# A change to a kernel

A Trainium2 kernel in raw Bass. Each change is traced through the code before it is run; then its result is given, and at the end why.

## The inputs

The reference program's inputs, by name, type and shape:

~~~text
x: float32 [625, 1024]
src: int32 [20000]
dst: int32 [20000]
edge_type_8: int32 [20000]
L0_gnn_W: float32 [1024, 1024]
L0_gnn_a: float32 [1, 2048]
L1_gnn_weight: float32 [8, 1024, 1024]
L1_gnn_root: float32 [1024, 1024]
L1_gnn_bias: float32 [1024]
L1_gnn_w_gate: float32 [2048, 1024]
L1_gnn_b_gate: float32 [1024]
~~~

## The kernel

This version passes the check below. Parts that the changes do not touch are left out, as marked.

~~~python
import concourse.bass as bass
from concourse import mybir
from contextlib import ExitStack
def gat_rgcn_kernel(nc, dst_cols, src_cols, type_cols, dst_units, xT, x, weights, a, bias, b_gate, counts_dram, out):
    f32 = mybir.dt.float32
    f32r = mybir.dt.float32r
    bf16 = mybir.dt.bfloat16
    f16 = mybir.dt.float16
    i32 = mybir.dt.int32
    i16 = mybir.dt.int16
    ALU = mybir.AluOpType
    ACT = mybir.ActivationFunctionType
    X = mybir.AxisListType.X
    ds = bass.ds
    N, D = x.shape
    P = 128
    KT = D // P
    NT = -(-N // P)
    NP = NT * P
    H2 = D // 2
    R = counts_dram.shape[0]
    EPS = 1e-5
    SLOPE = 0.1
    FLT_MAX = 3.4028234e38
    TILES = dst_cols.shape[1]
    BODY = 5
    SLOT = [0, 1, 2, 0, 3]
    SLOTS = 1 + max(SLOT)
    SLOT_BEFORE = [max(b for b in range(2 * BODY) if b < s + BODY and SLOT[b % BODY] == SLOT[s]) % BODY for s in range(BODY)]
    ALL_TILES = -(-TILES // BODY) * BODY
    SUB = 2
    UNITS = dst_units.shape[0]
    WIN = P // R
    WINDOWS = NP // WIN
    PER = P // WIN
    CODES = NT * R
    SPLIT = NP // 2
    NE = N + N % 2
    NCOL = [(0, 320), (320, NE - 320)]
    PART_A = H2 // P
    RING = 4
    STEPS = R + 1
    ITEMS = 1 + 2 * KT
    GB = 3
    SUMS = 2 * KT
    def rows(t):
        return P if t < NT - 1 else N - P * (NT - 1)
    C_dram = nc.dram_tensor("C_dram", (R, NT, P, NP), f32, kind="Internal").ap()
    ctx = ExitStack()
    with ctx:
        def sem(name):
            return ctx.enter_context(nc.semaphore(name))
        def sb(name, shape, dt, where=ctx):
            return where.enter_context(nc.sbuf_tensor(name, shape, dt))
        M_hi = [sb("M_hi0", [P, KT, NP], f32r)]
        M_lo = [sb("M_lo0", [P, KT, NP], f32r)]
        w_raw = [sb(f"w_raw{b}", [P, H2], f32) for b in range(RING)]
        w_hi = [sb(f"w_hi{b}", [P, H2], f32r) for b in range(RING)]
        w_lo = [sb(f"w_lo{b}", [P, H2], f32r) for b in range(RING)]
        ident_r = sb("ident", [P, P], f32r)
        ones_r = sb("ones_r", [P, P], f32r)
        eps_col = sb("eps_col", [P, 1], f32)
        alr = sb("alr", [P, 2 * NT], f32)
        rowsum = sb("rowsum", [P, NT], f32)
        mv = sb("mv", [P, NT, 2], f32)
        scale = [sb(f"scale{b}", [P, NT], f32) for b in range(2)]
        rstd = sb("rstd", [P, NT], f32)
        stats = sb("stats", [P, NT, 2, 6], f32)
        dots = sb("dots", [P, 4 * NT], f32)
        key = sb("key", [P, ALL_TILES], f32)
        table = sb("table", [P, NP], f16)
        ident = ident_r[:, :].bitcast(f32)
        ones = ones_r[:, :].bitcast(f32)
        with ExitStack() as first:
            xT_raw = sb("xT_raw", [P, KT, N], f32, first)
            iota_i = sb("iota_i", [P, NP], i32, first)
        M1 = sb("M1", [P, 2, KT, NP], f32r)
        M_lo.append(M1[:, 0, :, :])
        M_hi.append(M1[:, 1, :, :])
        h_parts = M1[:, :, :, :].rearrange("p s a b -> p s (a b)").rearrange("p s (l t n) -> p (s l) t n", l=2, t=NT)
        def h_part(low, half, t, p=P):
            return h_parts[0:p, 2 * half + low, t, :]
# ... lines 83 to 104 left out
                reach = sb("reach", [WINDOWS, 2, SUB * UNITS], f32, setup)
            att16 = sb("att16", [P, NT, NP], i16, early)
            hot = sb("hot", [P, SLOTS * NP], bf16, early)
            with ExitStack() as dotting:
                a_bc = sb("a_bc", [P, 2 * D], f32, dotting)
            al_bc = sb("al_bc", [P, NP], f32, early)
            tmp = [sb(f"tmp{b}", [P, NP], f32, early) for b in range(2)]
            diag = tmp[0]
        with ExitStack() as late:
            x1_hi = sb("x1_hi", [P, NT, D], f32r, late)
            x1_lo = sb("x1_lo", [P, NT, D], f32r, late)
            u = sb("u", [P, NT, D], f32, late)
            z = sb("z", [P, NT, D], f32, late)
            with ExitStack() as elu:
                gt = [sb(f"gt{b}", [P, D], f32, elu) for b in range(2)]
                et = [sb(f"et{b}", [P, D], f32, elu) for b in range(2)]
            with ExitStack() as agg:
                C_hi = sb("C_hi", [P, NT, NP], f32r, agg)
            xf = sb("xf", [P, NT, D], f32, late)
        g_parts = [m[:, :, :].rearrange("p a b -> p (a b)") for m in (M_hi[0], M_lo[0])]
        def last_w(low, k):
            return g_parts[low][:, k * H2:(k + 1) * H2]
        ps = ctx.enter_context(nc.psum_tensor("ps", [P, 8 * H2], f32))
        def bank(b, p=P, c0=0, c=H2):
            return ps[0:p, b * H2 + c0:b * H2 + c0 + c]
        def pair(b, p=P):
            return ps[0:p, 2 * b * H2:2 * (b + 1) * H2]
        def xw_bank(t):
            return t if t < NT - 1 else 7
        SUM_BANK = 7
        def turn_bank(j, part):
            return 6 if (j, part) == (NT - 1, 1) else 4
        def turn_blocks(part):
            return (0, PART_A) if part == 0 else (PART_A, NT)
        def hp_pair(t):
            return t % 4
        def x1T_pair(t):
            return 1 + t % 3
# ... lines 143 to 148 left out
        raw_here = [sem(f"raw_here{b}") for b in range(RING)]
        w_hi_done = sem("w_hi_done")
        w_lo_done = sem("w_lo_done")
        w_used = sem("w_used")
        pool_consts = sem("pool_consts")
        dve_step = sem("dve_step")
# ... lines 155 to 170 left out
        u_ready = sem("u_ready")
        u_drained = sem("u_drained")
# ... lines 173 to 197 left out
        g_ready = sem("g_ready")
        g_drained = sem("g_drained")
        scale_ready = sem("scale_ready")
        sum_hi_done = sem("sum_hi_done")
        uT_ready = sem("uT_ready")
        uT_hi_done = sem("uT_hi_done")
        uT_lo_done = sem("uT_lo_done")
        tanh_done = sem("tanh_done")
        xf_done = sem("xf_done")
        d_done = sem("d_done")
        var_done = sem("var_done")
        std2_done = sem("std2_done")
        y2_done = sem("y2_done")
        out_done = sem("out_done")
        SEG_Z = 2
        SEG_U = 4
        SEG_G = SEG_U + 2 * STEPS
        def chunk_rows(n, k):
            block = n // 2 if n < SEG_Z else STEPS + 2 if n < SEG_U else n // 2 - 1
            return block * D + k * P, (n % 2) * H2
        def used_before(n):
            return n * (KT - 1)
        def filled(n):
            return n * NT + NT
        def last_bank(t):
            return 5 + t if t < GB else t - GB
        EARLY = 2 * NT
        ALL = KT * NT
        SPREAD = 18
        def items(w):
            lo, hi = [EARLY + (ALL - EARLY) * v // SPREAD for v in (w, w + 1)] if w < SPREAD else (ALL, ALL)
            return [divmod(i, NT) for i in range(lo, hi)]
        SPLIT_AT = {RING: 0, RING + 1: 1, RING + 2: 3, RING + 3: 6}
        DRAIN_FROM = SPREAD - 2
        AL_W = DRAIN_FROM + NT
        E_W = [AL_W + 2, AL_W + 4, AL_W + 8, AL_W + 10, AL_W + 14]
        def mult_w(j):
            return max(E_W[j] + 3, PER * j + 13)
        def hp_w(j, t):
            return min(mult_w(j) + 3 + t, WINDOWS - 1)
        PE_ENGINE, DVE_ENGINE = mybir.EngineType.PE, mybir.EngineType.DVE
        def window_range(engine, w):
            why = "a count of tiles of the edge list, worked out above"
            _, lo_hi = nc.values_load_multi_w_load_instructions(
                lohi_row[0:1, w, :], engines=(engine,), min_val=0, max_val=ALL_TILES - BODY + 1, skip_runtime_bounds_check_because=why)
            return lo_hi
        block = ctx.enter_context(nc.Block())
        @block.sync
        def _(sp):
            def load_chunk(n, k, at=None, first=False):
                if not first:
                    sp.wait_ge(w_lo_done, 8 * n + k - RING + 1)
                r0, c0 = at or chunk_rows(n, k)
                sp.dma_start(w_raw[k % RING][:, :], weights[ds(r0, P), c0:c0 + H2]).then_inc(raw_here[k % RING], 16)
            def load_ahead(n, last=False):
                for k in range(KT):
                    if k < KT - RING:
                        load_chunk(n, k + RING)
                    elif not last:
                        load_chunk(n + 1, k + RING - KT)
            def flush(j):
                sp.wait_ge(window_copied, PER * (j + 1) + 1)
                for m in range(NT):
                    sp.dma_start(C_dram[:, m, :, j * P:(j + 1) * P].rearrange("r p n -> p r n"),
                                 Cst[j % 2][:, m, :, :].bitcast(f32)).then_inc(flushed[j], 16)
            def load_counts(i):
                sp.dma_start(C_hi[:, :, :].bitcast(f32), C_dram[ds(i, 1), :, :, :].rearrange("o m p n -> p (o m) n"))\
                  .then_inc(c_here, 16)
            sp.dma_start(units_i[:, :], dst_units).then_inc(edges_here, 16)
            sp.dma_start(ints[:, 0, :], dst_cols).then_inc(edges_here, 16)
            sp.dma_start(ints[:, 1, :], src_cols).then_inc(edges_here, 16)
            sp.dma_start(ints[:, 2, :], type_cols).then_inc(edges_here, 16)
            for k in range(KT):
                if k < RING:
                    load_chunk(0, k, first=True)
                sp.dma_start(xT_raw[:, k, :], xT[k * P:(k + 1) * P, :]).then_inc(xT_here[k], 16)
            sp.dma_start(a_bc[:, :], a[0, :].partition_broadcast(P)).then_inc(a_here, 16)
            load_ahead(0)
            load_ahead(1)
            for j in range(NT - 1):
                flush(j)
            for j in range(NT - 1):
                sp.wait_ge(flushed[j], 16 * NT)
            sp.wait_ge(turned, 2 * (NT - 1))
            for t in range(NT):
                even = P if t < NT - 1 else rows(t) // 16 * 16
                sp.dma_start(u[0:even, t, :], x[t * P:t * P + even, :]).then_inc(x_here[t], 16)
                if even < rows(t):
                    sp.dma_start(u[even:rows(t), t, :], x[t * P + even:N, :]).then_inc(x_here[t], 16)
            flush(NT - 1)
            sp.wait_ge(y_done, NT)
            sp.wait_ge(flushed[NT - 1], 16 * NT)
            load_counts(0)
            sp.wait_ge(turned, 2 * NT)
            for t in range(NT):
                sp.dma_start(z[:, t, :], b_gate.partition_broadcast(P)).then_inc(z_here, 16)
            load_ahead(SEG_Z)
            sp.wait_ge(x1T_ready, NT)
            sp.wait_ge(x1_lo_done, NT)
            for t in range(NT):
                sp.dma_start(u[:, t, :], bias.partition_broadcast(P)).then_inc(u_here, 16)
            load_ahead(SEG_Z + 1)
            def step_loads(i, last):
                for h in range(2):
                    n = 2 * i + SEG_U + h
                    for k in range(KT - RING):
                        load_chunk(n, k + RING, at=((i + 1) * D + (k + RING) * P, h * H2))
                    for k in range(RING):
                        load_chunk(n + 1, k, at=((i + 1 + h) * D + k * P, (1 - h) * H2))
                if not last:
                    sp.wait_ge(g_ready, ITEMS * (i + 1))
                    load_counts(i + 1)
            with sp.Fori(0, R // 2 - 1) as j:
                for s in range(2):
                    step_loads(2 * j + s, False)
            step_loads(R - 2, False)
            step_loads(R - 1, True)
            for n in range(SEG_U + 2 * R, SEG_G + 2):
                load_ahead(n, last=n == SEG_G + 1)
            for t in range(NT - 1):
                sp.wait_ge(y2_done, t + 1)
                sp.dma_start(out[t * P:(t + 1) * P, :], u[:, t, :]).then_inc(out_done, 16)
            sp.wait_ge(y2_done, NT)
            even = rows(NT - 1) // 16 * 16
            for r0, r1 in ((0, even), (even, rows(NT - 1))):
                sp.dma_start(out[P * (NT - 1) + r0:P * (NT - 1) + r1, :], u[r0:r1, NT - 1, :]).then_inc(out_done, 16)
            sp.wait_ge(out_done, 16 * (NT + 1))
        @block.gpsimd
        def _(pool):
            pool.iota(iota_i[:, :], pattern=[[1, CODES], [P // 2, WIN]], base=0, channel_multiplier=0).then_inc(pool_consts, 1)
            pool.iota(part_col[:, :], pattern=[[0, 1]], base=0, channel_multiplier=1,
                      allow_small_or_imprecise_dtypes=True).then_inc(pool_consts, 1)
            pool.iota(iota_s[:, :], pattern=[[1, P]], base=0, channel_multiplier=0,
                      allow_small_or_imprecise_dtypes=True).then_inc(pool_consts, 1)
            pool.iota(iota_up[:, :, :], pattern=[[1, SUB], [SUB, UNITS]], base=1, channel_multiplier=0,
                      allow_small_or_imprecise_dtypes=True).then_inc(pool_consts, 1)
            pool.iota(iota_down[:, :, :], pattern=[[-1, SUB], [-SUB, UNITS]], base=1000, channel_multiplier=0,
                      allow_small_or_imprecise_dtypes=True).then_inc(pool_consts, 1)
            pool.iota(iota_body[:, :], pattern=[[BODY, ALL_TILES // BODY]], base=0, channel_multiplier=0,
                      allow_small_or_imprecise_dtypes=True).then_inc(pool_consts, 1)
            def split_chunk(n, k):
                pool.wait_ge(w_hi_done, 8 * n + k + 1)
                pool.tensor_tensor(w_lo[k % RING][:, :], w_raw[k % RING][:, :], w_hi[k % RING][:, :].bitcast(f32),
                                   ALU.subtract).then_inc(w_lo_done, 1)
            def last_chunk(k):
                pool.wait_ge(w_hi_done, 8 * (SEG_G + 1) + k + 1)
                pool.tensor_tensor(last_w(1, k), w_raw[k % RING][:, :], last_w(0, k).bitcast(f32),
                                   ALU.subtract).then_inc(w_lo_done, 1)
            def minus_x(t):
                r = slice(0, rows(t))
                pool.wait_ge(tanh_done, t + 1)
                pool.wait_ge(xf_done, t + 1)
                pool.tensor_tensor(u[r, t, :], u[r, t, :], xf[r, t, :], ALU.subtract).then_inc(d_done, 1)
            def split_ahead(n, last=False):
                for k in range(KT):
                    if k < KT - RING:
                        split_chunk(n, k + RING)
                    elif not last:
                        split_chunk(n + 1, k + RING - KT)
            pool.wait_ge(window_counted, WINDOWS)
            for k in range(RING):
                split_chunk(SEG_Z, k)
            for t in range(NT):
                pool.wait_ge(x1_hi_done, t + 1)
                pool.tensor_tensor(x1_lo[0:rows(t), t, :], u[0:rows(t), t, :], x1_hi[0:rows(t), t, :].bitcast(f32),
                                   ALU.subtract).then_inc(x1_lo_done, 1)
            split_ahead(SEG_Z)
            split_ahead(SEG_Z + 1)
            with pool.Fori(0, R // 2) as j:
                for half in range(4):
                    split_ahead(4 * j + SEG_U + half)
            split_ahead(SEG_U + 2 * R)
            pool.wait_ge(g_drained, ITEMS + ITEMS * R)
            for k in range(KT):
                split_chunk(SEG_U + 2 * R + 1 + (k + RING) // KT, (k + RING) % KT)
                if k < NT:
                    r = slice(0, rows(k))
                    pool.tensor_tensor(xf[r, k, :], x1_hi[r, k, :].bitcast(f32), x1_lo[r, k, :].bitcast(f32), ALU.add)\
                        .then_inc(xf_done, 1)
            for k in range(KT):
                if k < RING:
                    split_chunk(SEG_G, k + RING)
                else:
                    last_chunk(k - RING)
                if k >= KT - NT:
                    minus_x(k - KT + NT)
            for k in range(RING, KT):
                last_chunk(k)
        @block.scalar
        def _(act):
            act.sem_inc(window_copied, 1)
            def split_chunk(n, k, first=False):
                act.wait_ge(raw_here[k % RING], 32 * n + 16 * (k // RING) + 16)
                if not first:
                    m, j = (n, k - RING) if k >= RING else (n - 1, k + KT - RING)
                    if j == KT - 1:
                        act.wait_ge(u_ready, filled(m))
                    else:
                        act.wait_ge(w_used, used_before(m) + j + 1)
                nc.scalar.copy(w_hi[k % RING][:, :], w_raw[k % RING][:, :]).then_inc(w_hi_done, 1)
            def split_ahead(n, last=False):
                for k in range(KT):
                    if k < KT - RING:
                        split_chunk(n, k + RING)
                    elif not last:
                        split_chunk(n + 1, k + RING - KT)
            for k in range(KT):
                if k < RING:
                    split_chunk(0, k, first=True)
                act.wait_ge(xT_here[k], 16)
                nc.scalar.copy(M_hi[0][:, k, 0:N], xT_raw[:, k, :]).then_inc(xT_hi_done, 1)
            for k in range(RING):
                split_chunk(0, k + RING)
            def copy_h(half, t):
                act.wait_ge(u_ready, NT * half + t + 1)
                nc.scalar.copy(h_part(0, half, t, rows(t)), bank(xw_bank(t), rows(t))).then_inc(h_hi_done, 1)
            for t in range(NT):
                copy_h(0, t)
            for k in range(RING):
                split_chunk(1, k)
            def copy_window(w):
                j, v = divmod(w, PER)
                act.wait_ge(window_counted, w + 1)
                if v == 0 and j >= 2:
                    act.wait_ge(flushed[j - 2], 16 * NT)
                    act.wait_ge(turned, 2 * (j - 1))
                nc.scalar.copy(Cst[j % 2][:, :, :, v * WIN:(v + 1) * WIN].rearrange("p m r d -> p (m r) d")
                               .rearrange("p (b q) d -> p b q d", b=2),
                               ps[:, 5 * H2:7 * H2].rearrange("p (b n) -> p b n", b=2)[:, :, 0:SPLIT]
                               .rearrange("p b (q d) -> p b q d", d=WIN)).then_inc(window_copied, 1)
            def copy_turned(j, part):
                m0, m1 = turn_blocks(part)
                act.wait_ge(turned, 2 * j + part + 1)
                nc.scalar.copy(att16[:, j, m0 * P:m1 * P], bank(turn_bank(j, part), c=(m1 - m0) * P)).then_inc(turned_read, 1)
            def add_ar(j):
                act.wait_ge(al_copied, 1)
                if j >= 2:
                    act.wait_ge(attT_lo_done, j - 1)
                nc.scalar.activation(tmp[j % 2][:, :], al_bc[:, :], ACT.Identity, bias=alr[:, NT + j:NT + j + 1])\
                  .then_inc(sum_done, 1)
            def exp_e(j):
                act.wait_ge(leaky_done, j + 1)
                nc.scalar.activation(tmp[j % 2][:, :], tmp[j % 2][:, :], ACT.Exp, scale=-1.0).then_inc(exp_done, 1)
            def att_high(j):
                act.wait_ge(att_done, j + 1)
                nc.scalar.copy(M_hi[0][:, j, :], tmp[j % 2][:, :]).then_inc(attT_hi_done, 1)
            for w in range(WINDOWS):
# ... lines 445 to 472 left out
            def exp_relu(t):
                act.wait_ge(hp_ready, t + 1)
                if t == 0:
                    act.wait_ge(rowsum_done, 1)
                if t >= 2:
                    act.wait_ge(y_done, t - 1)
                s = rowsum[0:rows(t), t:t + 1]
                nc.scalar.activation(et[t % 2][0:rows(t), :], pair(hp_pair(t), rows(t)), ACT.Exp, scale=s).then_inc(elu_exp, 1)
                nc.scalar.activation(gt[t % 2][0:rows(t), :], pair(hp_pair(t), rows(t)), ACT.Relu, scale=s).then_inc(hp_read, 1)
            def std(t0, t1):
                act.wait_ge(y_done, t1)
                nc.scalar.activation(rstd[:, t0:t1], mv[:, t0:t1, 1], ACT.Sqrt, bias=eps_col[:, :]).then_inc(std_done, 1)
            def x1T_high(t):
                act.wait_ge(x1T_ready, t + 1)
                nc.scalar.copy(M_hi[0][:, :, t * P:t * P + rows(t)],
                               pair(x1T_pair(t)).rearrange("p (k n) -> p k n", k=KT)[:, :, 0:rows(t)]).then_inc(x1T_hi_done, 1)
# ... lines 489 to 499 left out
            for t in range(NT):
                nc.scalar.copy(x1_hi[0:rows(t), t, :], u[0:rows(t), t, :]).then_inc(x1_hi_done, 1)
            split_ahead(SEG_Z)
            split_ahead(SEG_Z + 1)
            def sums_high(i, odd, half):
                for e in range(half * SUMS // 2, (half + 1) * SUMS // 2):
                    c0, cn = NCOL[e % 2]
                    act.wait_ge(g_ready, ITEMS * i + e + 2)
                    nc.scalar.copy(M_hi[1 - odd][:, e // 2, c0:c0 + cn], bank(5 + (e + 1) % GB, c=cn)).then_inc(sum_hi_done, 1)
            def step_work(i, odd):
                for half in range(2):
                    split_ahead(2 * i + SEG_U + half)
                    sums_high(i, odd, half)
            with act.Fori(0, R // 2) as j:
                for s in range(2):
                    step_work(2 * j + s, s)
            def last_chunk(k):
                act.wait_ge(raw_here[k % RING], 32 * (SEG_G + 1) + 16 * (k // RING) + 16)
                if k == 0:
                    act.wait_ge(u_ready, filled(SEG_G - 1))
                nc.scalar.copy(last_w(0, k), w_raw[k % RING][:, :]).then_inc(w_hi_done, 1)
            def turned_u(t, kh):
                act.wait_ge(uT_ready, kh * NT + t + 1)
                nc.scalar.copy(M_hi[1][:, 4 * kh:4 * kh + 4, t * P:t * P + rows(t)],
                               bank(5 + (kh * NT + t) % GB).rearrange("p (k n) -> p k n", k=4)[:, :, 0:rows(t)])\
                  .then_inc(uT_hi_done, 1)
            split_ahead(SEG_U + 2 * R)
            for kh in range(2):
                n = SEG_G - 1 + kh
                split_chunk(n, RING)
                for t in range(GB):
                    turned_u(t, kh)
                split_chunk(n, RING + 1)
                for t in range(GB, NT):
                    turned_u(t, kh)
                for k in range(RING + 2, KT):
                    split_chunk(n, k)
                if kh == 0:
                    for k in range(RING):
                        split_chunk(n + 1, k)
            for k in range(KT):
                last_chunk(k)
                if k < NT:
                    act.wait_ge(uT_lo_done, 2 * NT)
                    nc.scalar.activation(u[0:rows(k), k, :], u[0:rows(k), k, :], ACT.Tanh).then_inc(tanh_done, 1)
            for t in range(NT):
                act.wait_ge(var_done, t + 1)
                nc.scalar.activation(rstd[0:rows(t), t:t + 1], mv[0:rows(t), t, 1:2], ACT.Sqrt,
                                     bias=eps_col[0:rows(t), :]).then_inc(std2_done, 1)
        @block.vector
        def _(dve):
            steps = [0]
            def step(ins):
                steps[0] += 1
                ins.then_inc(dve_step, 1)
                dve.wait_ge(dve_step, steps[0])
            v = nc.vector
            dve.sem_inc(u_drained, NT)
# ... lines 558 to 597 left out
            step(v.tensor_scalar(lohi[:, 5:6], lohi[:, 5:6], float(BODY), float(1 - BODY), ALU.mult, ALU.add))
            v.tensor_tensor(lohi[:, 7:8], lohi[:, 5:6], lohi[:, 6:7], ALU.add).then_inc(lohi_done, 1)
            def split_low(n, k):
                dve.wait_ge(w_hi_done, 8 * n + k + 1)
                v.tensor_tensor(w_lo[k % RING][:, :], w_raw[k % RING][:, :], w_hi[k % RING][:, :].bitcast(f32),
                                ALU.subtract).then_inc(w_lo_done, 1)
            def one_hots(t0, t1):
                n = t1 - t0
                v.tensor_tensor(oh_s[:, t0 * P:t1 * P].rearrange("p (t s) -> p t s", s=P),
                                iota_s[:, :].unsqueeze(1).broadcast_to([P, n, P]),
                                src_h[:, t0:t1].unsqueeze(2).broadcast_to([P, n, P]), ALU.is_equal).then_inc(oh_done, 1)
# ... lines 609 to 637 left out
            def leaky(j):
                dve.wait_ge(sum_done, j + 1)
                v.scalar_tensor_tensor(tmp[j % 2][:, :], tmp[j % 2][:, :], SLOPE, tmp[j % 2][:, :], ALU.mult, ALU.max)\
                 .then_inc(leaky_done, 1)
            def att_mult(j):
                dve.wait_ge(exp_done, j + 1)
                dve.wait_ge(turned_read, 2 * j + 2)
                v.scalar_tensor_tensor(tmp[j % 2][:, :], tmp[j % 2][:, :], FLT_MAX, att16[:, j, :], ALU.min, ALU.mult)\
                 .then_inc(att_done, 1)
            def att_low(j):
                dve.wait_ge(attT_hi_done, j + 1)
                v.tensor_tensor(M_lo[0][:, j, :], tmp[j % 2][:, :], M_hi[0][:, j, :].bitcast(f32), ALU.subtract)\
                 .then_inc(attT_lo_done, 1)
# ... lines 651 to 699 left out
            def normalize(t0, t1, batch):
                dve.wait_ge(std_done, batch)
                step(v.reciprocal(rstd[:, t0:t1], rstd[:, t0:t1]))
                for t in range(t0, t1):
                    r = slice(0, rows(t))
                    v.tensor_scalar(u[r, t, :], u[r, t, :], mv[r, t, 0:1], rstd[r, t:t + 1], ALU.subtract, ALU.mult)\
                     .then_inc(x1_done, 1)
            def x1T_low(t):
                dve.wait_ge(x1T_hi_done, t + 1)
                v.tensor_tensor(M_lo[0][:, :, t * P:t * P + rows(t)],
                                pair(x1T_pair(t)).rearrange("p (k n) -> p k n", k=KT)[:, :, 0:rows(t)],
                                M_hi[0][:, :, t * P:t * P + rows(t)].bitcast(f32), ALU.subtract).then_inc(x1T_lo_done, 1)
# ... lines 712 to 723 left out
            for half in range(2):
                for t in range(NT):
                    r, c = slice(0, rows(t)), slice(half * H2, (half + 1) * H2)
                    dve.wait_ge(u_ready, NT * (SEG_Z + half) + t + 1)
                    v.tensor_tensor(z[r, t, c], bank(t, rows(t)), z[r, t, c], ALU.add).then_inc(u_drained, 1)
            dve.wait_ge(u_here, 16 * NT)
            def add_u(i, odd, half, t):
                r = slice(0, rows(t))
                if t == 0 and half == 0 and not (isinstance(i, int) and i == 0):
                    dve.wait_ge(scale_ready, i + 1)
                dve.wait_ge(u_ready, 2 * NT * i + NT * (SEG_U + half) + t + 1)
                v.scalar_tensor_tensor(u[r, t, half * H2:(half + 1) * H2], bank(t, rows(t)), scale[odd][r, t:t + 1],
                                       u[r, t, half * H2:(half + 1) * H2], ALU.mult, ALU.add).then_inc(u_drained, 1)
            def invert(i, odd):
                dve.wait_ge(g_ready, ITEMS * i + 1)
                v.tensor_scalar(scale[1 - odd][:, :], bank(5, c=2 * NT).rearrange("p (t c) -> p t c", c=2)[:, :, 0],
                                1.0, None, ALU.max).then_inc(g_drained, 1)
                dve.wait_ge(g_drained, ITEMS * (i + 1) + 1)
                v.reciprocal(scale[1 - odd][:, :], scale[1 - odd][:, :]).then_inc(scale_ready, 1)
            def sum_low(i, odd, e):
                c0, cn = NCOL[e % 2]
                dve.wait_ge(sum_hi_done, SUMS * i + e + 1)
                v.tensor_tensor(M_lo[1 - odd][:, e // 2, c0:c0 + cn], bank(5 + (e + 1) % GB, c=cn),
                                M_hi[1 - odd][:, e // 2, c0:c0 + cn].bitcast(f32), ALU.subtract).then_inc(g_drained, 1)
            def step_work(i, odd):
                for half in range(2):
                    add_u(i, odd, half, 0)
                    if half == 0:
                        invert(i, odd)
                    for n in range(SUMS // 2):
                        sum_low(i, odd, half * SUMS // 2 + n)
                        if n < NT - 1:
                            add_u(i, odd, half, n + 1)
# ... lines 757 to 760 left out
            for half in range(2):
                for t in range(NT):
                    add_u(R, 0, half, t)
                for t in range(NT):
                    it = half * NT + t
                    dve.wait_ge(uT_hi_done, it + 1)
                    v.tensor_tensor(M_lo[1][:, 4 * half:4 * half + 4, t * P:t * P + rows(t)],
                                    bank(5 + it % GB).rearrange("p (k n) -> p k n", k=4)[:, :, 0:rows(t)],
                                    M_hi[1][:, 4 * half:4 * half + 4, t * P:t * P + rows(t)].bitcast(f32), ALU.subtract)\
                        .then_inc(uT_lo_done, 1)
            def gate(t, half, from_bank):
                r, c = slice(0, rows(t)), slice(half * H2, (half + 1) * H2)
                dve.wait_ge(u_ready, NT * (SEG_G + half) + t + 1)
                v.tensor_tensor(z[r, t, c], bank(from_bank, rows(t)), z[r, t, c], ALU.add).then_inc(u_drained, 1)
                dve.wait_ge(u_drained, NT * (SEG_G + half) + t + 1 + NT)
                dve.wait_ge(d_done, t + 1)
                step(v.tensor_tensor(z[r, t, c], z[r, t, c], u[r, t, c], ALU.mult))
                step(v.scalar_tensor_tensor(u[r, t, c], xf[r, t, c], 2.0, z[r, t, c], ALU.mult, ALU.add))
                step(v.bn_stats(stats[r, t, half, :], u[r, t, c]))
            for t in range(NT):
                gate(t, 0, t)
            for t in range(NT):
                r = slice(0, rows(t))
                gate(t, 1, last_bank(t))
                v.bn_aggr(mv[r, t, :], stats[r, t, :, :]).then_inc(var_done, 1)
                dve.wait_ge(std2_done, t + 1)
                step(v.reciprocal(rstd[r, t:t + 1], rstd[r, t:t + 1]))
                v.tensor_scalar(u[r, t, :], u[r, t, :], mv[r, t, 0:1], rstd[r, t:t + 1], ALU.subtract, ALU.mult)\
                    .then_inc(y2_done, 1)
        @block.tensor
        def _(pe):
            mm = nc.tensor.matmul
            for s in range(BODY):
                if SLOT_BEFORE[s] >= s:
                    pe.sem_inc(counted[SLOT_BEFORE[s]], 1)
            pe.wait_ge(units_diag_done, 1)
            for c in range(2):
                last = mm(ps[0:WINDOWS, (4 + c) * H2:(4 + c) * H2 + SUB * UNITS], ones[0:UNITS, 0:WINDOWS],
# ... lines 799 to 805 left out
            def product_item(k, t, lhs_hi, lhs_lo, opens, closes_, to=None):
                c = slice(t * P, t * P + rows(t))
                o = bank(t if to is None else to, rows(t))
                mm(o, lhs_hi[:, k, c], w_hi[k % RING][:, :], start=opens, stop=False)
                mm(o, lhs_lo[:, k, c], w_hi[k % RING][:, :], start=False, stop=False)
                last = mm(o, lhs_hi[:, k, c], w_lo[k % RING][:, :], start=False, stop=closes_)
                if closes_:
                    last.then_inc(u_ready, 1)
                elif t == NT - 1:
                    last.then_inc(w_used, 1)
            def xw_item(half, k, t):
                if t == 0:
                    pe.wait_ge(w_lo_done, 8 * half + k + 1)
                    if half == 0:
                        pe.wait_ge(xT_lo_done, k + 1)
                if k == 0:
                    pe.wait_ge(u_drained, NT * half + t + 1)
                product_item(k, t, M_hi[0], M_lo[0], k == 0, k == KT - 1, to=xw_bank(t))
            for i in range(ALL):
# ... lines 825 to 838 left out
            def att_h(t, d, half):
                c, k = slice(t * P, t * P + rows(t)), slice(0, rows(d))
                o = bank(2 * hp_pair(t) + half, rows(t))
                mm(o, M_hi[0][k, d, c], h_parts[k, 2 * half, d, :], start=d == 0, stop=False)
                mm(o, M_lo[0][k, d, c], h_parts[k, 2 * half, d, :], start=False, stop=False)
                return mm(o, M_hi[0][k, d, c], h_parts[k, 2 * half + 1, d, :], start=False, stop=d == NT - 1)
            def row_sums(d):
                k = slice(0, rows(d))
                for t in range(NT):
                    for m, att in enumerate((M_hi[0], M_lo[0])):
                        last = mm(bank(SUM_BANK, c0=2 * t, c=2), att[k, d, t * P:(t + 1) * P], ones_r[k, 0:2],
                                  start=d == 0 and t == 0 and m == 0, stop=d == NT - 1, skip_group_check=True)
                if d == NT - 1:
                    last.then_inc(sums_ready, 1)
# ... lines 853 to 896 left out
            E = NT - 1
# ... lines 898 to 927 left out
            def product(n, lhs_hi, lhs_lo, before, open_=True, close=True, sums_before=None):
                for k in range(KT):
                    pe.wait_ge(w_lo_done, 8 * n + k + 1)
                    if sums_before is not None:
                        pe.wait_ge(g_drained, sums_before + 1 + 2 * (k + 1))
                    for t in range(NT):
                        if k == 0 and open_ and before is not None:
                            pe.wait_ge(u_drained, before + t + 1)
                        product_item(k, t, lhs_hi, lhs_lo, open_ and k == 0, close and k == KT - 1)
# ... lines 937 to 949 left out
            def aggregate(i, half):
# ... lines 951 to 958 left out
                for e in range(half * SUMS // 2, (half + 1) * SUMS // 2):
# ... lines 960 to 962 left out
                    if e + 1 >= GB:
                        pe.wait_ge(g_drained, ITEMS * (i + 1) + e + 2 - GB)
                    for m in range(NT):
                        r = slice(0, rows(m))
# ... lines 967 to 969 left out
            def step_work(i, odd):
                for half in range(2):
                    n = 2 * i + SEG_U + half
                    product(n, M_hi[odd], M_lo[odd], 2 * NT * i + NT * (SEG_U + half),
                            sums_before=ITEMS * i if half == 0 else None)
                    aggregate(i, half)
            with pe.Fori(0, R // 2) as j:
                for s in range(2):
                    step_work(2 * j + s, s)
            def turn_u(t, kh):
                it = kh * NT + t
                pe.wait_ge(u_drained, NT * (SEG_G - 2 + kh) + t + 1 + NT)
                if it >= GB:
                    pe.wait_ge(uT_lo_done, it - GB + 1)
                for k in range(4):
                    last = nc.tensor.transpose(bank(5 + it % GB, c0=k * P, c=rows(t)),
# ... lines 986 to 990 left out
            for kh, m in ((0, 0), (1, 1)):
                n = SEG_G - 1 + kh
                for k in range(KT):
                    pe.wait_ge(w_lo_done, 8 * n + k + 1)
                    if kh == 1 and k % 4 == 0:
                        pe.wait_ge(uT_lo_done, NT + NT * (k // 4))
                    for t in range(NT):
                        if k == 0:
                            pe.wait_ge(u_drained, NT * n + t + 1)
                        product_item(k, t, M_hi[m], M_lo[m], k == 0, k == KT - 1)
                    if k < 2:
                        for t in range(GB) if k == 0 else range(GB, NT):
                            turn_u(t, kh)
            for t in range(NT):
                if t >= GB:
                    pe.wait_ge(u_drained, NT * SEG_G + t - GB + 1 + NT)
                c, o = slice(t * P, t * P + rows(t)), bank(last_bank(t), rows(t))
                for k in range(KT):
                    if t == 0:
                        pe.wait_ge(w_lo_done, 8 * (SEG_G + 1) + k + 1)
                    mm(o, M_hi[1][:, k, c], last_w(0, k), start=k == 0, stop=False)
                    mm(o, M_lo[1][:, k, c], last_w(0, k), start=False, stop=False)
                    last = mm(o, M_hi[1][:, k, c], last_w(1, k), start=False, stop=k == KT - 1)
                last.then_inc(u_ready, 1)
def kernel(**inputs):
    import numpy as np
    import concourse.bacc as bacc
    from concourse import mybir
    from concourse.bass_utils import run_bass_kernel_spmd
    x = np.ascontiguousarray(inputs["x"])
    n, d = x.shape
    relations = inputs["L1_gnn_weight"].shape[0]
    edges = inputs["dst"].shape[0]
    tiles = 2 * -(-edges // 256)
    far = 1 << 20
    def padded(v, fill):
        row = np.full((tiles * 128,), fill, np.int32)
        row[:edges] = v
        return row
    dst = padded(inputs["dst"], far)
    w_gate = np.asarray(inputs["L1_gnn_w_gate"])
    arrays = {
        "dst_cols": np.ascontiguousarray(dst.reshape(tiles, 128).T),
        "src_cols": np.ascontiguousarray(padded(inputs["src"], 0).reshape(tiles, 128).T),
        "type_cols": np.ascontiguousarray(padded(inputs["edge_type_8"], 0).reshape(tiles, 128).T),
        "dst_units": dst.reshape(tiles // 2, 256),
        "xT": np.ascontiguousarray(x.T),
        "x": x,
        "weights": np.concatenate([np.asarray(inputs["L0_gnn_W"]), np.asarray(inputs["L1_gnn_root"]),
                                   np.asarray(inputs["L1_gnn_weight"]).reshape(relations * d, d), w_gate]),
        "a": np.ascontiguousarray(inputs["L0_gnn_a"]),
        "bias": np.ascontiguousarray(inputs["L1_gnn_bias"]),
        "b_gate": np.ascontiguousarray(inputs["L1_gnn_b_gate"]),
    }
    nc = bacc.Bacc("TRN2", target_bir_lowering=False, num_devices=1)
    args = [nc.dram_tensor(name, v.shape, mybir.dt.from_np(v.dtype), kind="ExternalInput").ap() for name, v in arrays.items()]
    counts = nc.dram_tensor("counts_dram", (relations, -(-n // 128), 128, 128 * -(-n // 128)), mybir.dt.int16, kind="Internal").ap()
    out = nc.dram_tensor("out", (n, d), mybir.dt.float32, kind="ExternalOutput").ap()
    gat_rgcn_kernel(nc, *args, counts, out)
    return run_bass_kernel_spmd(nc, [arrays], core_ids=[0]).results[0]["out"]
~~~

## The check

Each version is built for the chip and then run in the instruction-level simulator with its race detector on. The run must end, and the outputs must be finite and agree with the reference within bounds. A version can fail by a data race, a semaphore race, a deadlock, NaN or inf, wrong values, a read of memory that it has not written, or a refusal by the build. The simulator fills memory that was never written with NaN and refuses most reads of bytes that still belong to an earlier tile.

## Change 1, to the kernel above

~~~diff
--- before.py
+++ after.py
@@ -66,6 +66,9 @@
         scale = [sb(f"scale{b}", [P, NT], f32) for b in range(2)]
         rstd = sb("rstd", [P, NT], f32)
         stats = sb("stats", [P, NT, 2, 6], f32)
+        h_sum = sb("h_sum", [P, NT, 2], f32)
+        h_sq = sb("h_sq", [P, NT], f32)
+        h_neg_mean = sb("h_neg_mean", [P, NT], f32)
         dots = sb("dots", [P, 4 * NT], f32)
         key = sb("key", [P, ALL_TILES], f32)
         table = sb("table", [P, NP], f16)
@@ -111,19 +114,24 @@
             tmp = [sb(f"tmp{b}", [P, NP], f32, early) for b in range(2)]
             diag = tmp[0]
         with ExitStack() as late:
-            x1_hi = sb("x1_hi", [P, NT, D], f32r, late)
-            x1_lo = sb("x1_lo", [P, NT, D], f32r, late)
-            u = sb("u", [P, NT, D], f32, late)
-            z = sb("z", [P, NT, D], f32, late)
+            with ExitStack() as agg:
+                C_hi = sb("C_hi", [P, NT, NP], f32r, agg)
+                space = sb("space", [P, NT * (D - NP)], f32, agg)
+                x1_lo = sb("x1_lo", [P, NT, D], f32r, agg)
             with ExitStack() as elu:
                 gt = [sb(f"gt{b}", [P, D], f32, elu) for b in range(2)]
                 et = [sb(f"et{b}", [P, D], f32, elu) for b in range(2)]
-            with ExitStack() as agg:
-                C_hi = sb("C_hi", [P, NT, NP], f32r, agg)
             xf = sb("xf", [P, NT, D], f32, late)
+            last_raw = [sb(f"last_raw{k}", [P, H2], f32, late) for k in range(RING)]
+            space2 = sb("space2", [P, NT * D - RING * H2], f32, late)
+            u = sb("u", [P, NT, D], f32, late)
+            z = sb("z", [P, NT, D], f32, late)
+            x1_hi = sb("x1_hi", [P, NT, D], f32r, late)
         g_parts = [m[:, :, :].rearrange("p a b -> p (a b)") for m in (M_hi[0], M_lo[0])]
         def last_w(low, k):
             return g_parts[low][:, k * H2:(k + 1) * H2]
+        def raw_of_last(k):
+            return (last_raw[k] if k < RING else w_raw[k % RING])[:, :]
         ps = ctx.enter_context(nc.psum_tensor("ps", [P, 8 * H2], f32))
         def bank(b, p=P, c0=0, c=H2):
             return ps[0:p, b * H2 + c0:b * H2 + c0 + c]
@@ -204,7 +212,11 @@
         uT_lo_done = sem("uT_lo_done")
         tanh_done = sem("tanh_done")
         xf_done = sem("xf_done")
-        d_done = sem("d_done")
+        last_here = [sem(f"last_here{k}") for k in range(KT)]
+        last_hi_done = sem("last_hi_done")
+        last_lo_done = sem("last_lo_done")
+        h_mean_done = sem("h_mean_done")
+        h_sq_done = sem("h_sq_done")
         var_done = sem("var_done")
         std2_done = sem("std2_done")
         y2_done = sem("y2_done")
@@ -222,6 +234,7 @@
         def last_bank(t):
             return 5 + t if t < GB else t - GB
         EARLY = 2 * NT
+        Q = H2 // 2
         ALL = KT * NT
         SPREAD = 18
         def items(w):
@@ -312,8 +325,14 @@
                     step_loads(2 * j + s, False)
             step_loads(R - 2, False)
             step_loads(R - 1, True)
-            for n in range(SEG_U + 2 * R, SEG_G + 2):
-                load_ahead(n, last=n == SEG_G + 1)
+            for n in range(SEG_U + 2 * R, SEG_G + 1):
+                load_ahead(n, last=n == SEG_G)
+            sp.wait_ge(xf_done, NT)
+            for k in range(KT):
+                if k >= RING:
+                    sp.wait_ge(w_lo_done, 8 * SEG_G + k + 1)
+                r0, c0 = chunk_rows(SEG_G + 1, k)
+                sp.dma_start(raw_of_last(k), weights[ds(r0, P), c0:c0 + H2]).then_inc(last_here[k], 16)
             for t in range(NT - 1):
                 sp.wait_ge(y2_done, t + 1)
                 sp.dma_start(out[t * P:(t + 1) * P, :], u[:, t, :]).then_inc(out_done, 16)
@@ -340,14 +359,9 @@
                 pool.tensor_tensor(w_lo[k % RING][:, :], w_raw[k % RING][:, :], w_hi[k % RING][:, :].bitcast(f32),
                                    ALU.subtract).then_inc(w_lo_done, 1)
             def last_chunk(k):
-                pool.wait_ge(w_hi_done, 8 * (SEG_G + 1) + k + 1)
-                pool.tensor_tensor(last_w(1, k), w_raw[k % RING][:, :], last_w(0, k).bitcast(f32),
-                                   ALU.subtract).then_inc(w_lo_done, 1)
-            def minus_x(t):
-                r = slice(0, rows(t))
-                pool.wait_ge(tanh_done, t + 1)
-                pool.wait_ge(xf_done, t + 1)
-                pool.tensor_tensor(u[r, t, :], u[r, t, :], xf[r, t, :], ALU.subtract).then_inc(d_done, 1)
+                pool.wait_ge(last_hi_done, k + 1)
+                pool.tensor_tensor(last_w(1, k), raw_of_last(k), last_w(0, k).bitcast(f32),
+                                   ALU.subtract).then_inc(last_lo_done, 1)
             def split_ahead(n, last=False):
                 for k in range(KT):
                     if k < KT - RING:
@@ -374,14 +388,15 @@
                     r = slice(0, rows(k))
                     pool.tensor_tensor(xf[r, k, :], x1_hi[r, k, :].bitcast(f32), x1_lo[r, k, :].bitcast(f32), ALU.add)\
                         .then_inc(xf_done, 1)
-            for k in range(KT):
-                if k < RING:
-                    split_chunk(SEG_G, k + RING)
-                else:
-                    last_chunk(k - RING)
-                if k >= KT - NT:
-                    minus_x(k - KT + NT)
-            for k in range(RING, KT):
+            split_chunk(SEG_G, RING)
+            last_chunk(0)
+            split_chunk(SEG_G, RING + 1)
+            last_chunk(1)
+            split_chunk(SEG_G, RING + 2)
+            last_chunk(2)
+            last_chunk(3)
+            split_chunk(SEG_G, RING + 3)
+            for k in range(4, KT):
                 last_chunk(k)
         @block.scalar
         def _(act):
@@ -514,38 +529,58 @@
                 for s in range(2):
                     step_work(2 * j + s, s)
             def last_chunk(k):
-                act.wait_ge(raw_here[k % RING], 32 * (SEG_G + 1) + 16 * (k // RING) + 16)
+                act.wait_ge(last_here[k], 16)
                 if k == 0:
                     act.wait_ge(u_ready, filled(SEG_G - 1))
-                nc.scalar.copy(last_w(0, k), w_raw[k % RING][:, :]).then_inc(w_hi_done, 1)
+                nc.scalar.copy(last_w(0, k), raw_of_last(k)).then_inc(last_hi_done, 1)
+            def tanh(t):
+                nc.scalar.activation(u[0:rows(t), t, :], u[0:rows(t), t, :], ACT.Tanh).then_inc(tanh_done, 1)
             def turned_u(t, kh):
                 act.wait_ge(uT_ready, kh * NT + t + 1)
                 nc.scalar.copy(M_hi[1][:, 4 * kh:4 * kh + 4, t * P:t * P + rows(t)],
                                bank(5 + (kh * NT + t) % GB).rearrange("p (k n) -> p k n", k=4)[:, :, 0:rows(t)])\
                   .then_inc(uT_hi_done, 1)
             split_ahead(SEG_U + 2 * R)
-            for kh in range(2):
-                n = SEG_G - 1 + kh
-                split_chunk(n, RING)
-                for t in range(GB):
-                    turned_u(t, kh)
-                split_chunk(n, RING + 1)
-                for t in range(GB, NT):
-                    turned_u(t, kh)
-                for k in range(RING + 2, KT):
-                    split_chunk(n, k)
-                if kh == 0:
-                    for k in range(RING):
-                        split_chunk(n + 1, k)
-            for k in range(KT):
+            split_chunk(SEG_G - 1, RING)
+            for t in range(GB):
+                turned_u(t, 0)
+            split_chunk(SEG_G - 1, RING + 1)
+            for t in range(GB, NT):
+                turned_u(t, 0)
+            for k in range(RING + 2, KT):
+                split_chunk(SEG_G - 1, k)
+            for k in range(RING + 1):
+                split_chunk(SEG_G, k)
+            for t in range(GB):
+                turned_u(t, 1)
+            last_chunk(0)
+            split_chunk(SEG_G, RING + 1)
+            for t in range(GB, NT):
+                turned_u(t, 1)
+            last_chunk(1)
+            tanh(0)
+            tanh(1)
+            split_chunk(SEG_G, RING + 2)
+            last_chunk(2)
+            tanh(2)
+            last_chunk(3)
+            tanh(3)
+            split_chunk(SEG_G, RING + 3)
+            last_chunk(4)
+            tanh(4)
+            for k in range(5, KT):
                 last_chunk(k)
-                if k < NT:
-                    act.wait_ge(uT_lo_done, 2 * NT)
-                    nc.scalar.activation(u[0:rows(k), k, :], u[0:rows(k), k, :], ACT.Tanh).then_inc(tanh_done, 1)
-            for t in range(NT):
-                act.wait_ge(var_done, t + 1)
-                nc.scalar.activation(rstd[0:rows(t), t:t + 1], mv[0:rows(t), t, 1:2], ACT.Sqrt,
-                                     bias=eps_col[0:rows(t), :]).then_inc(std2_done, 1)
+            for t in range(NT - 1):
+                r = slice(0, rows(t))
+                act.wait_ge(h_mean_done, t + 1)
+                nc.scalar.activation(z[r, t, :], u[r, t, :], ACT.Square, bias=h_neg_mean[r, t:t + 1],
+                                     accum_out=h_sq[r, t:t + 1]).then_inc(h_sq_done, 1)
+                act.wait_ge(h_sq_done, t + 1)
+                nc.scalar.activation(rstd[r, t:t + 1], h_sq[r, t:t + 1], ACT.Sqrt, bias=eps_col[r, :], scale=1.0 / D)\
+                  .then_inc(std2_done, 1)
+            r = slice(0, rows(NT - 1))
+            act.wait_ge(var_done, 1)
+            nc.scalar.activation(rstd[r, NT - 1:NT], mv[r, NT - 1, 1:2], ACT.Sqrt, bias=eps_col[r, :]).then_inc(std2_done, 1)
         @block.vector
         def _(dve):
             steps = [0]
@@ -768,25 +803,52 @@
                                     bank(5 + it % GB).rearrange("p (k n) -> p k n", k=4)[:, :, 0:rows(t)],
                                     M_hi[1][:, 4 * half:4 * half + 4, t * P:t * P + rows(t)].bitcast(f32), ALU.subtract)\
                         .then_inc(uT_lo_done, 1)
+            def gate_rest(t):
+                r = slice(0, rows(t))
+                dve.wait_ge(tanh_done, t + 1)
+                dve.wait_ge(xf_done, t + 1)
+                step(v.tensor_tensor(u[r, t, :], u[r, t, :], xf[r, t, :], ALU.subtract))
+                step(v.tensor_tensor(z[r, t, :], z[r, t, :], u[r, t, :], ALU.mult))
+                step(v.scalar_tensor_tensor(z[r, t, :], xf[r, t, :], 2.0, z[r, t, :], ALU.mult, ALU.add))
             def gate(t, half, from_bank):
                 r, c = slice(0, rows(t)), slice(half * H2, (half + 1) * H2)
                 dve.wait_ge(u_ready, NT * (SEG_G + half) + t + 1)
-                v.tensor_tensor(z[r, t, c], bank(from_bank, rows(t)), z[r, t, c], ALU.add).then_inc(u_drained, 1)
+                v.tensor_tensor(u[r, t, c], bank(from_bank, rows(t)), u[r, t, c], ALU.mult).then_inc(u_drained, 1)
                 dve.wait_ge(u_drained, NT * (SEG_G + half) + t + 1 + NT)
-                dve.wait_ge(d_done, t + 1)
-                step(v.tensor_tensor(z[r, t, c], z[r, t, c], u[r, t, c], ALU.mult))
-                step(v.scalar_tensor_tensor(u[r, t, c], xf[r, t, c], 2.0, z[r, t, c], ALU.mult, ALU.add))
-                step(v.bn_stats(stats[r, t, half, :], u[r, t, c]))
+                step(v.scalar_tensor_tensor(u[r, t, c], u[r, t, c], 1.0, z[r, t, c], ALU.mult, ALU.add,
+                                            accum_out=h_sum[r, t, half:half + 1]))
+            quarters = stats[:, 0:2, :, :].rearrange("p a b s -> p (a b) s")
+            def gate_quarter(q, from_bank, from_col):
+                t = NT - 1
+                r, c = slice(0, rows(t)), slice(q * Q, (q + 1) * Q)
+                at = NT * SEG_G + NT if q < 2 else NT * SEG_G + 2 * NT + q - 2
+                dve.wait_ge(u_ready, at)
+                step(v.tensor_tensor(u[r, t, c], bank(from_bank, rows(t), c0=from_col, c=Q), u[r, t, c], ALU.mult))
+                step(v.tensor_tensor(u[r, t, c], u[r, t, c], z[r, t, c], ALU.add))
+                step(v.bn_stats(quarters[r, q, :], u[r, t, c]))
+            def normalized(t, mean, op):
+                r = slice(0, rows(t))
+                dve.wait_ge(std2_done, t + 1)
+                step(v.reciprocal(rstd[r, t:t + 1], rstd[r, t:t + 1]))
+                v.tensor_scalar(u[r, t, :], u[r, t, :], mean, rstd[r, t:t + 1], op, ALU.mult).then_inc(y2_done, 1)
             for t in range(NT):
+                gate_rest(t)
+            for t in range(NT - 1):
                 gate(t, 0, t)
-            for t in range(NT):
+            for q in range(2):
+                gate_quarter(q, NT - 1, q * Q)
+            dve.sem_inc(u_drained, 1)
+            for t in range(NT - 1):
                 r = slice(0, rows(t))
                 gate(t, 1, last_bank(t))
-                v.bn_aggr(mv[r, t, :], stats[r, t, :, :]).then_inc(var_done, 1)
-                dve.wait_ge(std2_done, t + 1)
-                step(v.reciprocal(rstd[r, t:t + 1], rstd[r, t:t + 1]))
-                v.tensor_scalar(u[r, t, :], u[r, t, :], mv[r, t, 0:1], rstd[r, t:t + 1], ALU.subtract, ALU.mult)\
-                    .then_inc(y2_done, 1)
+                v.tensor_scalar(h_neg_mean[r, t:t + 1], h_sum[r, t, 1:2], h_sum[r, t, 0:1], -1.0 / D, ALU.add, ALU.mult)\
+                 .then_inc(h_mean_done, 1)
+                normalized(t, h_neg_mean[r, t:t + 1], ALU.add)
+            r = slice(0, rows(NT - 1))
+            for q in range(2, 4):
+                gate_quarter(q, last_bank(NT - 1) + q - 2, 0)
+            v.bn_aggr(mv[r, NT - 1, :], quarters[r, :, :]).then_inc(var_done, 1)
+            normalized(NT - 1, mv[r, NT - 1, 0:1], ALU.subtract)
         @block.tensor
         def _(pe):
             mm = nc.tensor.matmul
@@ -1004,14 +1066,19 @@
             for t in range(NT):
                 if t >= GB:
                     pe.wait_ge(u_drained, NT * SEG_G + t - GB + 1 + NT)
-                c, o = slice(t * P, t * P + rows(t)), bank(last_bank(t), rows(t))
-                for k in range(KT):
-                    if t == 0:
-                        pe.wait_ge(w_lo_done, 8 * (SEG_G + 1) + k + 1)
-                    mm(o, M_hi[1][:, k, c], last_w(0, k), start=k == 0, stop=False)
-                    mm(o, M_lo[1][:, k, c], last_w(0, k), start=False, stop=False)
-                    last = mm(o, M_hi[1][:, k, c], last_w(1, k), start=False, stop=k == KT - 1)
-                last.then_inc(u_ready, 1)
+                c = slice(t * P, t * P + rows(t))
+                pieces = [(0, H2)] if t < NT - 1 else [(0, Q), (Q, H2)]
+                for f0, f1 in pieces:
+                    if f0 > 0:
+                        pe.wait_ge(u_drained, NT * SEG_G + t - GB + 2 + NT)
+                    o = bank(last_bank(t) + (f0 > 0), rows(t), c=f1 - f0)
+                    for k in range(KT):
+                        if t == 0:
+                            pe.wait_ge(last_lo_done, k + 1)
+                        mm(o, M_hi[1][:, k, c], last_w(0, k)[:, f0:f1], start=k == 0, stop=False)
+                        mm(o, M_lo[1][:, k, c], last_w(0, k)[:, f0:f1], start=False, stop=False)
+                        last = mm(o, M_hi[1][:, k, c], last_w(1, k)[:, f0:f1], start=False, stop=k == KT - 1)
+                    last.then_inc(u_ready, 1)
 def kernel(**inputs):
     import numpy as np
     import concourse.bacc as bacc
~~~

### Trace

1. Hunks in order.
 - `h_sum`, `h_sq`, `h_neg_mean` are added.
 - The `late` group is re-laid: `C_hi`, `space`, `x1_lo` in `agg`; then `gt`/`et`; then `xf`, `last_raw`, `space2`, `u`, `z`, `x1_hi`.
 - `raw_of_last` is added. `d_done` goes; `last_here[8]`, `last_hi_done`, `last_lo_done`, `h_mean_done`, `h_sq_done` come. `Q = H2 // 2`.
 - Sync: segment SEG_G+1 is loaded by its own loop.
 - Pool: `minus_x` goes and the split order is written out.
 - Scalar: order written out, `tanh(t)` earlier, Square and Sqrt for the deviation.
 - Vector: `gate_rest`, a new `gate`, `gate_quarter`, `normalized`.
 - PE: tile NT-1 of the last segment in two pieces.

2. Sizes. The `range(KT)` constants give KT=8, D=1024, H2=512; five tanh calls fit NT=5, NP=640; R=8 fits the edge type. Then SEG_G=22, ITEMS=17, RING=4, GB=3.

3. Layout, from the base of `late`.
 - Old: x1_hi 0, x1_lo 20480, u 40960, z 61440, gt/et or C_hi or xf from 81920, end 102400.
 - New: C_hi 0–12800, space to 20480 (5·384·4=7680), x1_lo 20480–40960. gt/et are at 0–16384, xf at 0–20480, last_raw at 20480–28672, space2 to 40960. Then u 40960, z 61440, x1_hi 81920–102400.
 - u and z keep their offsets, and the end is the same. The new permanent tensors hold 40+20+20 bytes.
 - The visible permanents come to about 110 KB, so with 102400 the sum is near 212500 against about 208 KiB (224 less 16 KiB, as the Trainium skill's SBUF page has it). The total is approximate, but the growth is little.

4. Can `gt`/`et` at offset 0 strike a live early buffer? `exp_relu` waits `hp_ready`. That follows all `attT_lo_done`, hence `turned_read`, hence every count. Compute readers are therefore finished.
 - Only the last two flushes' reads of `Cst[1]` and `Cst[0]` could be in flight. Lines 83 to 104, which place them, are left out.
 - The waits hint at the place: u's load waits `flushed[3]` and `turned` 8, as an overlay of Cst[1] would need. z's waits `flushed[4]` and `turned` 10, as one of Cst[0] would need. Those two have not moved.
 - The printed lines show no conflict at 0–16384; a residual risk stays.

5. Overlays inside `late`. gt/et then C_hi: `load_counts(0)` waits `y_done` NT, which follows the last use of gt/et.
 - C_hi then xf: Pool waits `g_drained` 17+17·8=153, after every aggregate was read out.
 - x1_lo then last_raw: Sync waits `xf_done` NT, which follows Pool's reads and, through `g_drained`, PE's reads. Closed.

6. Sync loads. `range(20, 23)` ends with `load_ahead(22, last=True)`, which loads chunks (22,4..7). After `xf_done` 5 come four loads into last_raw. For k=4 the wait is `w_lo_done` 8·22+5=181, so (22,4) has been split before w_raw[0] is overwritten. For k=7 it is 184.
 Pool reads w_raw after ScalarE's copy, so both readers are done. Each chunk has its own `last_here[k]`, so no DMA shares a count.

7. Do the queues block one another? Scalar: (22,0..4), turned 0–2, last 0, (22,5), turned 3–4, last 1, tanh 0–1, (22,6), last 2, tanh 2, last 3, tanh 3, (22,7), last 4, tanh 4, last 5–7. Pool has the same interleaving: 22/4, L0, 22/5, L1, 22/6, L2, L3, 22/7, L4–7.
 - (22,4) needs PE's k=0, (22,5) k=1, (22,6) k=2, (22,7) k=3. PE's k=1 needs only (22,1). Its transposes `it` 8 and 9 need `uT_lo_done` 6 and 7, from `turned_u(0..1,1)`, already issued.
 - PE's k=4 waits `uT_lo_done` 10, after `turned_u(4,1)`.
 - Sync needs `xf_done`, which Pool raises before (22,1). No cycle.

8. Does `last_chunk(0)` overwrite M_hi[0] too soon? It waits `u_ready` filled(21)=110, so the product that reads M[0] has closed. Pool writes M_lo[0] after `last_hi_done`. PE waits `last_lo_done` k+1. Closed.

9. The old tanh waited `uT_lo_done` 2·NT; the new one has no wait of its own. `turned_u(4,1)` before it waits `uT_ready` 10, after all transposes of u. PE itself waited for segments 20 and 21 to be drained. PE matmuls complete in program order, as the Trainium skill's TensorE page states, so every read of u is done.

10. Arithmetic. `gate_rest`: u=tanh−x, z=z·u+2x, waiting `tanh_done` and `xf_done`, each stepped. `gate`: u=bank·u, then u+z. This equals the old (z+bank)(tanh−x)+2x. One operand is PSUM, and the accumulator column is fp32 SBUF.

11. Counts. Segment 22 half: gates wait `u_ready` 111..114. Quarters 0–1 wait 115 and read bank 4 at columns 0 and 256. `u_drained` goes 116..119, then `sem_inc` gives 120. Second half: gate(0,1) waits `u_ready` 116 and `u_drained` 121. Quarter 2 waits 120, quarter 3 waits 121; PE raises 116..119 for t=0..3, then 120 and 121 for the pieces.
 The same-engine wait after bank·u is on its own increment, so the read-after-write is covered.

12. Banks. t=0..2 use 5, 6, 7, free since `uT_lo_done` 10. t=3 waits 116 and uses bank 0; t=4 waits 117 for bank 1 and 118 for bank 2. Those are gates (0,0), (1,0), (2,0), exactly the readers of 0, 1, 2. Quarter 2 reads bank 1 while PE fills bank 2: different banks.

13. Normalization. h_neg_mean = −(sum0+sum1)/D. ScalarE waits `h_mean_done`, squares u into z, which Vector has finished reading. It then waits `h_sq_done` and takes sqrt(h_sq/D+eps).
 Vector changes u only after `std2_done` t+1, so it cannot overtake the Square, and that wait also covers its read of h_neg_mean. The last tile has four equal bn_stats groups in stats slots 0–1, unused by then; `var_done` 1 and `std2_done` 5 agree. Output waits `y2_done`.

14. Weighing. The counts, orders and formulas agree. The riskiest access is `gt`/`et` at the base of the group; `hp_ready` closes it against compute readers, and only an unseen placement of `Cst` could reopen it. Next comes last_raw over x1_lo, closed by `sp.wait_ge(xf_done, NT)`. The forecast is a pass.

Verdict before the run: it passes the check (chance of passing: 79 in 100).

### Result

The version passed the check. It also gave the right result on a Trainium2 chip.

## Why change 1 passed

A near version failed with a data race:

~~~text
PsumBankConflict: PSUM bank conflict (core 0): DVE READ(ps) and the earlier PE WRITE(ps) both use PSUM bank 1, partitions 0-31, and nothing orders them: the earlier instruction is PE instruction #5450 and engine DVE is only synchronized with PE instructions through #5426.
Prior Instruction I-10071 :  PE Matmult out=[dt.float32@ps_set+768:[[4096, 113], [1, 256]]] in=[dt.float32r@M_lo0_set+3840:[[5120, 128], [1, 256]], dt.float32r@M1_set+10112:[[10240, 128], [1, 113]]] start_tensor_calc=False stop_tensor_calc=True tile_size=(128, 128) tile_position=(0, 0)  update:S[u_ready]++1
[cut]
~~~

From that version to this one:

~~~diff
--- before.py
+++ after.py
@@ -819,10 +819,10 @@
                                             accum_out=h_sum[r, t, half:half + 1]))
             quarters = stats[:, 0:2, :, :].rearrange("p a b s -> p (a b) s")
-            def gate_quarter(q, from_bank):
+            def gate_quarter(q, from_bank, from_col):
                 t = NT - 1
                 r, c = slice(0, rows(t)), slice(q * Q, (q + 1) * Q)
                 at = NT * SEG_G + NT if q < 2 else NT * SEG_G + 2 * NT + q - 2
                 dve.wait_ge(u_ready, at)
-                step(v.tensor_tensor(u[r, t, c], bank(from_bank, rows(t), c0=q % 2 * Q, c=Q), u[r, t, c], ALU.mult))
+                step(v.tensor_tensor(u[r, t, c], bank(from_bank, rows(t), c0=from_col, c=Q), u[r, t, c], ALU.mult))
                 step(v.tensor_tensor(u[r, t, c], u[r, t, c], z[r, t, c], ALU.add))
                 step(v.bn_stats(quarters[r, q, :], u[r, t, c]))
@@ -837,5 +837,5 @@
                 gate(t, 0, t)
             for q in range(2):
-                gate_quarter(q, NT - 1)
+                gate_quarter(q, NT - 1, q * Q)
             dve.sem_inc(u_drained, 1)
             for t in range(NT - 1):
@@ -847,5 +847,5 @@
             r = slice(0, rows(NT - 1))
             for q in range(2, 4):
-                gate_quarter(q, last_bank(NT - 1))
+                gate_quarter(q, last_bank(NT - 1) + q - 2, 0)
             v.bn_aggr(mv[r, NT - 1, :], quarters[r, :, :]).then_inc(var_done, 1)
             normalized(NT - 1, mv[r, NT - 1, 0:1], ALU.subtract)
@@ -1070,5 +1070,7 @@
                 pieces = [(0, H2)] if t < NT - 1 else [(0, Q), (Q, H2)]
                 for f0, f1 in pieces:
-                    o = bank(last_bank(t), rows(t), c0=f0, c=f1 - f0)
+                    if f0 > 0:
+                        pe.wait_ge(u_drained, NT * SEG_G + t - GB + 2 + NT)
+                    o = bank(last_bank(t) + (f0 > 0), rows(t), c=f1 - f0)
                     for k in range(KT):
                         if t == 0:
~~~

The likeliest place to break is tile NT-1 = 4 of the last segment, whose second half arrives in two pieces. `last_bank(4)` is 1. PE fills bank 1 with the first piece and raises `u_ready` to 120; quarter 2 may then read bank 1 while PE is already on the second piece. The rule comes from the Trainium skill's PSUM page and from the message: two engines may not use one bank and quadrant at once, whichever columns they touch.

`o = bank(last_bank(t) + (f0 > 0), rows(t), c=f1 - f0)` sends the second piece to bank 2. The added wait is for 110+4-3+2+5 = 118, which `gate(2, 0, 2)`, bank 2's last reader, raises.

The near version used `bank(last_bank(t), rows(t), c0=f0, c=f1 - f0)`. Its message shows the write at ps+768, which is bank 1, column 256. DVE is synchronized only through #5426, and #5450 lies 24 = 8·3 matmuls later: exactly the second piece, whose last matmul raises `u_ready`. The DVE read is likely quarter 2, since its wait for 120 is met by the first piece; the message does not print that read's address.

The trace in hindsight. Step 12 decided it: it gives 117 for bank 1, 118 for bank 2, and notes that quarter 2's bank differs from the one PE fills. Step 11's counts (115, 120, 121) recount correctly.

Step 4 rested on left-out lines: where `Cst` lies, and the waits before `hp_ready`. Step 3's total was an estimate. The pass settles in the simulator that the build finds the space and that no race is reported over `gt`/`et`; the chip run adds only that its result was right.

To carry over. When a matmul output is split so that VectorE can read the first part early, check that the parts lie in different PSUM banks or quadrants, and that PE waits for the last reader of each bank it takes.
